# A change to a kernel

A Trainium2 kernel in raw Bass. Each change is traced through the code before it is run; then its result is given, and at the end why.

## The inputs

From the reference program:

~~~python
kernel_name = 'mk_adj_ffn_d2_adj_r2_6a599c'
~~~

The reference program's inputs, by name, type and shape:

~~~text
x: float32 [128, 128, 128]
adj: int32 [128, 128, 128]
L0_gnn_W: float32 [128, 128]
L0_gnn_a_1: float32 [128, 1]
L0_gnn_a_2: float32 [128, 1]
L0_gnn_a_12: float32 [128, 128]
L0_gnn_W_1: float32 [128, 128]
L0_gnn_W_2: float32 [128, 128]
L0_ffn_gate_w: float32 [128, 8]
L0_ffn_gate_b: float32 [8]
L0_ffn_w1: float32 [8, 128, 512]
L0_ffn_b1: float32 [8, 512]
L0_ffn_w2: float32 [8, 512, 128]
L0_ffn_b2: float32 [8, 128]
L1_gnn_W: float32 [128, 128]
L1_gnn_a: float32 [2, 128]
L1_gnn_bias: float32 [128]
L1_ffn_W_gat: float32 [128, 16]
L1_ffn_att_src: float32 [4, 4]
L1_ffn_att_dst: float32 [4, 4]
L1_ffn_b_gat: float32 [16]
L1_ffn_ln_gamma: float32 [16]
L1_ffn_ln_beta: float32 [16]
L1_ffn_W1: float32 [4, 128, 256]
L1_ffn_b1: float32 [4, 256]
L1_ffn_W2: float32 [4, 256, 128]
L1_ffn_b2: float32 [4, 128]
L1_ffn_edge_index: int32 [2, 524288]
~~~

## The kernel

This version passes the check below. Parts that the changes do not touch are left out, as marked.

~~~python
import math
from contextlib import ExitStack
import concourse.bass as bass
from concourse import mybir
ALU = mybir.AluOpType
ACT = mybir.ActivationFunctionType
F32 = mybir.dt.float32
BF16 = mybir.dt.bfloat16
I32 = mybir.dt.int32
U32 = mybir.dt.uint32
AX_X = mybir.AxisListType.X
P = 128
GRAPHS = NODES = FEAT = 128
PER = 4
GROUPS = GRAPHS // PER
WIDE = PER * FEAT
EPS = 1e-5
SLOPE = 0.2
TOKENS = GRAPHS * NODES
# ... lines 20 to 34 left out
SEARCHES = 2 * NODES
# ... lines 36 to 39 left out
TAB = ROW + HEADS
# ... lines 41 to 45 left out
UNIT = 4
# ... lines 47 to 56 left out
def ge(engine, semaphore, value):
    if isinstance(value, int) and value <= 0:
        return
    engine.wait_ge(semaphore, value)
def across(ap, n):
    return bass.AP(ap.tensor, 0, [[0, P], [1, n]])
def pipeline(engine, first, step, total=GROUPS, after=0):
    for n in range(first, 4):
# ... lines 65 to 70 left out
def live(n, total=GROUPS):
    return not isinstance(n, int) or 0 <= n < total
# ... lines 73 to 75 left out
        last = act.activation(out[:, u, :], x[:, bass.ds(b, 1), :].rearrange("p o f -> p (o f)"), ACT.Identity,
                              bias=shift[:, bass.ds(b, 1)], scale=rstd[:, bass.ds(b, 1)])
    return last
def bn(dve, stats, x, g):
    for v in range(PER):
        q = g * PER + v
        last = dve.bn_stats(stats[:, bass.ds(q, 1), :].rearrange("p o s -> p (o s)"), x[:, bass.ds(q, 1), :].rearrange("p o f -> p (o f)"))
    return last
class Norm:
    def __init__(self, sem, tag, stats, scratch, rstd, shift):
        self.made, self.rooted, self.done = (sem(f"norm_{n}_{tag}") for n in ("step", "root", "done"))
        self.stats, self.scratch, self.rstd, self.shift = stats, scratch, rstd, shift
    def dve_before_root(self, dve):
        s, t = self.scratch, self.stats
        even, odd = t[:, :, 1], t[:, :, 4]
        dve.tensor_tensor(s[:, 0, :], even, odd, ALU.subtract).then_inc(self.made, 1)
        dve.wait_ge(self.made, 1)
        dve.scalar_tensor_tensor(s[:, 1, :], s[:, 0, :], 0.25, s[:, 0, :], ALU.mult, ALU.mult).then_inc(self.made, 1)
        dve.wait_ge(self.made, 2)
        dve.tensor_tensor(s[:, 0, :], t[:, :, 2], t[:, :, 5], ALU.add).then_inc(self.made, 1)
        dve.wait_ge(self.made, 3)
        dve.scalar_tensor_tensor(s[:, 2, :], s[:, 0, :], 1.0 / FEAT, s[:, 1, :], ALU.mult, ALU.add).then_inc(self.made, 1)
        dve.wait_ge(self.made, 4)
        dve.tensor_scalar(s[:, 2, :], s[:, 2, :], EPS, None, ALU.add).then_inc(self.made, 1)
    def act_root(self, act):
        act.wait_ge(self.made, 5)
        act.activation(self.scratch[:, 1, :], self.scratch[:, 2, :], ACT.Sqrt).then_inc(self.rooted, 1)
    def dve_behind_root(self, dve):
        s, t = self.scratch, self.stats
        dve.wait_ge(self.rooted, 1)
        dve.reciprocal(self.rstd[:, :], s[:, 1, :]).then_inc(self.made, 1)
        dve.tensor_tensor(s[:, 0, :], t[:, :, 1], t[:, :, 4], ALU.add).then_inc(self.made, 1)
        dve.wait_ge(self.made, 7)
        dve.scalar_tensor_tensor(self.shift[:, :], s[:, 0, :], -0.5, self.rstd[:, :], ALU.mult, ALU.mult).then_inc(self.done, 1)
class Attention:
    def __init__(self, sem, layer, x, masked, stats, rstd, shift, ident, w, view, small, banks, masked_s, key_made):
        def s(name):
            return sem(f"g{layer}_{name}")
        self.first = layer == 0
        self.x, self.masked, self.stats, self.rstd, self.shift, self.ident, self.w = x, masked, stats, rstd, shift, ident, w
        self.sides = 2 if self.first else 1
        self.feat, self.featT = view(0, 2, PER, FEAT), view(1024, 2, PER, NODES)
        self.right = view(2048, 4, PER, self.sides, FEAT)
        self.queries = view(6144, 2, PER, NODES)
        self.low, self.score = view(7168, PER, NODES), view(7680, 2, PER, NODES)
        self.probs, self.probsT = view(8704, 2, PER, NODES), view(9728, PER, NODES)
        self.out, self.under, self.grown = view(10240, PER, FEAT), view(10752, PER, FEAT), view(11264, PER, FEAT)
# ... lines 123 to 128 stand in the diff
        self.scored, self.low_s, self.score_s, self.below_s, self.exped, self.probs_turned, self.probsT_s, self.out_s = map(
            s, ("scored", "low", "score", "below", "exped", "probs_turned", "probsT", "out"))
        self.shared, self.held, self.under_s, self.grown_s, self.elu, self.updated, self.stats_s = map(
            s, ("shared", "held", "under", "grown", "elu", "updated", "stats"))
        self.masked_s = masked_s
    def act(self, act):
        pipeline(act, -4, lambda n, u: self.act_step(act, n, u), after=1)
    def act_step(self, act, n, u):
            m, b, a, f = n - 1, n + 2, n + 3, n + 4
            if live(n):
# ... lines 139 to 145 stand in the diff
            if live(m) and self.first:
                act.wait_ge(self.held, m + 1)
                act.activation(self.under[:, :, :], self.out[:, :, :], ACT.Relu, scale=-1.0).then_inc(self.under_s, 1)
            if live(a):
                act.wait_ge(self.turned, a + 1)
                ge(act, self.scored, a - 1)
                act.activation(self.featT[:, (u + 3) % 2, :, :], self.b_featT[:, :, :], ACT.Copy).then_inc(self.featT_s, 1)
            if live(m) and self.first:
                act.wait_ge(self.under_s, m + 1)
                ge(act, self.updated, m)
                act.activation(self.grown[:, :, :], self.under[:, :, :], ACT.Exp, scale=-1.0).then_inc(self.grown_s, 1)
            if live(f):
                ge(act, self.turned, f - 1)
                normalise(act, self.feat[:, (u + 4) % 2, :, :], self.x, self.rstd, self.shift, f).then_inc(self.normed, 1)
            if live(b):
                act.wait_ge(self.below_s, b + 1)
                ge(act, self.probs_turned, b - 1)
                for v in range(PER):
                    last = act.activation(self.probs[:, (u + 2) % 2, v, :], self.score[:, (u + 2) % 2, v, :], ACT.Exp,
                                          bias=self.below[:, (u + 2) % 2, v:v + 1])
                last.then_inc(self.exped, 1)
            if live(a) and self.first:
                act.wait_ge(self.asked, a + 1)
                ge(act, self.scored, a - 1)
                act.activation(self.queries[:, (u + 3) % 2, :, :], self.b_queries[:, :, :], ACT.Identity, bias=self.w["key_side"]).then_inc(self.queries_s, 1)
                act.wait_ge(self.righted, a + 1)
                ge(act, self.held, a - 3)
                act.activation(self.right[:, (u + 3) % 4, :, :, :], self.b_right[:, :, :, :], ACT.Copy).then_inc(self.right_s, 1)
    def pe(self, pe):
        pipeline(pe, -3, lambda n, u: self.pe_step(pe, n, u))
    def pe_step(self, pe, n, u):
            w = self.w
            b, a = n + 2, n + 3
            if live(n):
                pe.wait_ge(self.exped, n + 1)
                ge(pe, self.probsT_s, n)
                for v in range(PER):
                    last = pe.transpose(self.b_probsT[:, v, :], self.probs[:, u % 2, v, :], self.ident)
# ... lines 184 to 190 stand in the diff
                if self.first:
# ... lines 192 to 201 stand in the diff
                pe.wait_ge(self.normed, a + 1)
                ge(pe, self.featT_s, a)
                for v in range(PER):
                    last = pe.transpose(self.b_featT[:, v, :], self.feat[:, (u + 3) % 2, v, :], self.ident)
                last.then_inc(self.turned, 1)
            if live(n):
                pe.wait_ge(self.probsT_s, n + 1)
                pe.wait_ge(self.right_s, n + 1)
                ge(pe, self.held if self.first else self.updated, n)
                for v in range(PER):
                    pe.matmul(self.b_sum[:, 0, v:v + 1], self.probsT[:, v, :], w["ones"], start=True, stop=True)
                    last = pe.matmul(self.b_near[:, v, :], self.probsT[:, v, :], self.right[:, u, v, 0, :], start=True, stop=True)
                last.then_inc(self.out_s, 1)
            if live(a):
                f = self.featT[:, (u + 3) % 2, :, :]
                pe.wait_ge(self.featT_s, a + 1)
                if self.first:
                    ge(pe, self.queries_s, a)
                    pe.matmul(self.b_queries[:, :, :], w["bilinear"], f, start=True, stop=True).then_inc(self.asked, 1)
                ge(pe, self.right_s, a)
# ... lines 222 to 227 stand in the diff
        dve.wait_ge(self.out_s, m + 1)
        dve.reciprocal(self.share[:, :], self.b_sum[:, 0, 0:PER]).then_inc(self.shared, 1)
        dve.wait_ge(self.shared, m + 1)
        for v in range(PER):
            if self.first:
                last = dve.scalar_tensor_tensor(self.out[:, v, :], self.b_near[:, v, :], self.share[:, v:v + 1], self.right[:, m % 4, v, 1, :],
                                                ALU.mult, ALU.add)
            else:
                q = self.x[:, m * PER + v, :]
                last = dve.scalar_tensor_tensor(q, self.b_near[:, v, :], self.share[:, v:v + 1], q, ALU.mult, ALU.add)
        last.then_inc(self.held if self.first else self.updated, 1)
# ... lines 239 to 247 stand in the diff
        if not live(a):
            return
        dve.wait_ge(self.righted, a + 1)
        ge(dve, self.out_s, a - 3)
        dve.tensor_tensor(self.right[:, a % 4, :, 0, :], self.b_right[:, :, 0, :],
                          self.w["bias"].unsqueeze(1).to_broadcast([P, PER, FEAT]), ALU.add).then_inc(self.right_s, 1)
    def dve_updated(self, dve, m):
        if not live(m):
            return
        mine = self.x[:, m * PER:(m + 1) * PER, :]
        if self.first:
            dve.wait_ge(self.grown_s, m + 1)
            dve.scalar_tensor_tensor(self.out[:, :, :], self.grown[:, :, :], -1.0, self.out[:, :, :], ALU.add, ALU.max).then_inc(self.elu, 1)
            dve.wait_ge(self.elu, m + 1)
            dve.tensor_tensor(mine, mine, self.out[:, :, :], ALU.add).then_inc(self.updated, 1)
        dve.wait_ge(self.updated, m + 1)
        bn(dve, self.stats, self.x, m).then_inc(self.stats_s, 1)
class Projection:
    def __init__(self, sem, tag, x, rstd, shift, ident, weight, cols, into, view, banks, lo=0, turned_in=(0, 1), put_in=(2, 3)):
        self.feat, self.featT = view(lo, 2, PER, FEAT), view(lo + 1024, 2, PER, NODES)
        self.b_featT, self.b_out = ([banks[:, k, :].rearrange("p (v i) -> p v i", v=PER) for k in pair] for pair in (turned_in, put_in))
        self.ahead = len(set(turned_in))
        self.normed, self.turned, self.featT_s, self.projected, self.kept = (
            sem(f"{tag}_{n}") for n in ("normed", "turned", "featT", "projected", "kept"))
        self.x, self.rstd, self.shift, self.ident, self.weight, self.cols, self.into = x, rstd, shift, ident, weight, cols, into
    def act(self, act):
        pipeline(act, -2, lambda n, u: self.act_step(act, n, u))
    def act_step(self, act, n, u):
            a, f = n + 1, n + 2
            if live(a):
                act.wait_ge(self.turned, a + 1)
                ge(act, self.projected, a - 1)
                act.activation(self.featT[:, (u + 1) % 2, :, :], self.b_featT[(u + 1) % 2][:, :, :], ACT.Copy).then_inc(self.featT_s, 1)
            if live(f):
                ge(act, self.turned, f - 1)
                normalise(act, self.feat[:, u % 2, :, :], self.x, self.rstd, self.shift, f).then_inc(self.normed, 1)
    def pe(self, pe):
        pipeline(pe, -1, lambda n, u: self.pe_step(pe, n, u))
    def pe_step(self, pe, n, u):
            a = n + 1
            if live(a):
                pe.wait_ge(self.normed, a + 1)
                ge(pe, self.featT_s, a - self.ahead + 1)
                for v in range(PER):
                    last = pe.transpose(self.b_featT[(u + 1) % 2][:, v, :], self.feat[:, (u + 1) % 2, v, :], self.ident)
                last.then_inc(self.turned, 1)
            if live(n):
                pe.wait_ge(self.featT_s, n + 1)
                ge(pe, self.kept, n - self.ahead + 1)
                for v in range(PER):
                    last = pe.matmul(self.b_out[u % 2][:, v, 0:self.cols], self.featT[:, u % 2, v, :], self.weight, start=True, stop=True)
                last.then_inc(self.projected, 1)
    def dve(self, dve, n):
        dve.wait_ge(self.projected, n + 1)
        dve.tensor_scalar(self.into[:, n * PER:(n + 1) * PER, :], self.b_out[n % 2][:, :, 0:self.cols], 1.0, None, ALU.mult).then_inc(self.kept, 1)
def front(nc, sem, a, x, stats, scratch, rstd, shift, masked, tab, W, fills, ident, ones, upto, row_id, wanted, counted, found,
          keys_dram, slots_dram, rows_dram, edges_dram, ids_dram, table_dram):
    with ExitStack() as ctx:
        def sb(name, shape, dt=F32):
            return ctx.enter_context(nc.sbuf_tensor(name, shape, dt))
        ping, pong = sb("sort_ping", [P, COLS]), sb("sort_pong", [P, COLS])
        sense, bits = sb("sort_sense", [P, 14]), sb("sort_bits", [P, 8], I32)
        zeros = sb("zeros", [P, CLEAR])
        adjacent = sb("adjacent", [P, ADJ_SLOTS, WIDE], I32)
        arena = sb("arena", [P, ARENA])
        row_ids, counts, coarse = sb("row_ids", [P, SEARCHES], U32), sb("counts", [P, SEARCHES]), sb("coarse", [P, FAN])
        send = sb("send", [P, GRAPHS], U32)
        mark, mark_i = sb("mark", [P, GRAPHS, 2]), sb("mark_i", [P, GRAPHS], I32)
        token_of = sb("token_of", [P, 4, PER], U32)
        att_small = sb("att_small", [P, 16])
        gate_w, gate_b = sb("gate_w", [P, EXPERTS]), sb("gate_b", [P, EXPERTS])
        gat_w, att, att_part = sb("gat_w", [P, TAB]), sb("att", [P, 2, GAT]), sb("att_part", [P, 2, GAT])
        b1, b2 = sb("b1", [P, 2, HC]), sb("b2", [1, 2, FEAT])
        banks = ctx.enter_context(nc.psum_tensor("banks", [P, 8, 512], F32))
        def view(lo, *shape):
            flat = arena[:, lo:lo + math.prod(shape)]
            names = "abcde"[:len(shape)]
            return flat.rearrange(f"p ({' '.join(names)}) -> p {' '.join(names)}", **dict(zip(names, shape)))
        edges_in, x_in, gate_in, gat_in, gat_made, key_made = (sem(n) for n in ("edges_in", "x_in", "gate_in", "gat_in", "gat_made", "key_made"))
        zeroed, slots_clear, cleared, masked_s = (sem(n) for n in ("zeroed", "slots_clear", "cleared", "masked"))
        adj_in = [sem(f"adj_in{c}") for c in range(ADJ_SLOTS)]
        made, half_ready, turned, copied, sorted_s, keys_out, ids_s, ids_out = (
            sem(f"sort_{n}") for n in ("step", "half_ready", "turned", "copied", "sorted", "keys_out", "ids", "ids_out"))
        norms = [Norm(sem, tag, stats, scratch, rstd, shift) for tag in ("gnn0", "x0", "gnn1")]
        first_stats = sem("first_stats")
        att0 = Attention(sem, 0, x, masked, stats, rstd, shift, ident,
# ... lines 334 to 340 stand in the diff
        gate = Projection(sem, "gate", x, rstd, shift, ident, gate_w[:, :], EXPERTS, logits, view, banks)
        LAG, CHUNK = 12, GROUPS // 4
        gat = Projection(sem, "gat", x, rstd, shift, ident, gat_w[:, :], TAB, tab, view, banks, 4096, (1, 1), (3, 3))
        gat_norms = []
        for c in range(GROUPS // CHUNK):
            cols = slice(c * CHUNK * PER, (c + 1) * CHUNK * PER)
            gat_norms.append(Norm(sem, f"gat{c}", stats[:, cols, :], scratch[:, :, cols], rstd[:, cols], shift[:, cols]))
        tabled = sem("tabled")
        grown, chosen, tot, scan, work = (view(lo, GRAPHS, EXPERTS) for lo in (3072, 4096, 5120, 6144, 7168))
        best, prob, pos, base, kept = (view(8192 + k * GRAPHS, GRAPHS) for k in range(5))
        order = view(8832, 2, EXPERTS)
        order_i = view(8848, 2, EXPERTS).bitcast(I32)
        incl, total = (banks[:, k:k + 2, :].rearrange("p b (n e) -> p (b n) e", e=EXPERTS) for k in (4, 2))
        route, exped, ranked, ordered, routed = (sem(f"route_{n}") for n in ("step", "exp", "ranked", "order", "done"))
        sent_feat = view(8944, 2, PER, SLOT)
        sent_normed, sent = sem("sent_normed"), (sem("sent_even"), sem("sent_odd"))
        STEPS = EXPERTS * SLOT_GROUPS
        w1, w2 = view(9984, 2, HIDDEN), view(11008, 2, HC, FEAT)
        RING = 5
        rows = [view(7168 + k * PER * SLOT, PER, SLOT) for k in range(RING)]
        rowsT, hid, res = view(1024, 2, WIDE), view(2048, 2, HC, WIDE), view(6144, 2, PER, FEAT)
        b_rowsT = banks[:, 0, :].rearrange("p (r i) -> p r i", r=PER)
        b_hid, b_res = banks[:, 1:4, :], banks[:, 4:6, :].rearrange("p u (r i) -> p u r i", r=PER)
        w_in, res_out = ((sem(f"x0_{n}_even"), sem(f"x0_{n}_odd")) for n in ("w", "out"))
        rows_in = [sem(f"x0_rows{k}") for k in range(RING)]
        rows_turned, rowsT_s, hid_mm, hid_s, res_mm, res_s = (sem(f"x0_{n}") for n in ("turned", "rowsT", "hid_mm", "hid", "res_mm", "res"))
        slots_v = slots_dram.rearrange("(k p r) d -> k p r d", p=P, r=PER)
        tokens_v = rows_dram.rearrange("(b i) d -> i b d", i=NODES)
        token_s, marked, unwritten = sem("x0_token"), sem("marked"), sem("unwritten")
        got = view(0, 2, PER, FEAT)
        came, added, got_stats = (sem("got_even"), sem("got_odd")), sem("got_added"), sem("got_stats")
        BATCH, SEARCH = 8, 8
        def rank_views():
            free = from_to["sorted"][1]
            def part_of(lo, *shape):
                names = "abcd"[:len(shape)]
                return free[:, lo:lo + math.prod(shape)].rearrange(f"p ({' '.join(names)}) -> p {' '.join(names)}", **dict(zip(names, shape)))
            hot_node = free[:, 0:BATCH * P].bitcast(BF16).rearrange("p (u c j) -> p u c j", u=2, c=BATCH)
            hot_graph = free[:, BATCH * P:3 * BATCH * P].bitcast(BF16).rearrange("p (u c j) -> p u c j", u=2, c=BATCH)
            lo = 3 * BATCH * P
            return (hot_node, hot_graph, part_of(lo, 3 * P), part_of(lo + 3 * P, 3 * P).bitcast(I32), part_of(lo + 6 * P, 2, FAN),
                    part_of(lo + 7 * P, 2, FAN).bitcast(I32))
        held, whole, below = (adjacent[:, c, 0:2 * P].bitcast(F32) for c in range(3))
        b_held, b_upto, b_whole = (banks[:, k, 0:2 * P] for k in (0, 1, 2))
        span_s, rank, hot, counted_s, summed, ranked_s = (sem(f"rank_{n}") for n in ("span", "step", "hot", "counted", "summed", "done"))
        flat_adj = adjacent[:, :, :].rearrange("p c f -> p (c f)").bitcast(F32)
        fetched = flat_adj[:, 0:2 * SEARCH * FAN].rearrange("p (u c f) -> p u c f", u=2, c=SEARCH)
        before = flat_adj[:, 2 * SEARCH * FAN:3 * SEARCH * FAN].rearrange("p (c f) -> p c f", c=SEARCH)
# ... lines 389 to 399 left out
        def clear(sp, table, done):
            flat = table.rearrange("(p r) d -> p (r d)", p=P)
            width = math.gcd(flat.shape[1], CLEAR)
            for c in range(clears(table)):
                part = flat[:, c * CLEAR * REPEAT:min((c + 1) * CLEAR * REPEAT, flat.shape[1])].rearrange("p (r w) -> p r w", w=width)
                sp.dma_start(part, zeros[:, 0:width].unsqueeze(1).to_broadcast(list(part.shape))).then_inc(done, 16)
        @block.vector
        def _(dve):
# ... lines 408 to 501 left out
            dve.tensor_tensor(att_part[:, :, :], att[:, :, :], gat_w[:, 0:GAT].unsqueeze(1).to_broadcast([P, 2, GAT]), ALU.mult).then_inc(gat_made, 1)
# ... lines 503 to 505 left out
            for g in range(GROUPS):
                bn(dve, stats, x, g).then_inc(first_stats, 1)
            dve.wait_ge(first_stats, GROUPS)
# ... lines 509 to 511 left out
            for n in range(-2, GROUPS + 1):
# ... lines 513 to 516 left out
            dve.wait_ge(att0.stats_s, GROUPS)
# ... lines 518 to 520 left out
            for n in range(GROUPS):
# ... lines 522 to 524 left out
            asked = [0]
            def link2(ins):
                ins.then_inc(route, 1)
                asked[0] += 1
                dve.wait_ge(route, asked[0])
            def wide(ap):
                return ap.unsqueeze(2).to_broadcast([P, GRAPHS, EXPERTS])
            def each(ap):
                return ap.unsqueeze(1).to_broadcast([P, GRAPHS, EXPERTS])
            dve.wait_ge(gate.kept, GROUPS)
# ... lines 535 to 546 left out
            dve.wait_ge(exped, 1)
# ... lines 548 to 560 left out
            link2(dve.tensor_scalar(kept[:, :], pos[:, :], float(CAPACITY), None, ALU.is_lt))
            link2(dve.scalar_tensor_tensor(base[:, :], pos[:, :], float(CAPACITY - 1), base[:, :], ALU.min, ALU.add))
            link2(dve.tensor_tensor(mark[:, :, 1], prob[:, :], kept[:, :], ALU.mult))
            link2(dve.tensor_scalar(kept[:, :], kept[:, :], -float(1 << 20), float(1 << 20), ALU.mult, ALU.add))
            link2(dve.tensor_tensor(base[:, :], base[:, :], kept[:, :], ALU.add))
# ... lines 566 to 581 left out
            link(dve.tensor_scalar(part_i[:, 0, :], coarse[:, :].bitcast(I32), LOG_NODES, NODES - 1, ALU.logical_shift_right, ALU.bitwise_and))
# ... lines 583 to 586 left out
            for c in range(FAN // BATCH):
                ge(dve, counted_s, c - 1)
                cols = slice(c * BATCH, (c + 1) * BATCH)
                dve.tensor_tensor(hot_node[:, c % 2, :, :], span[:, 0:P].unsqueeze(1).to_broadcast([P, BATCH, P]),
                                  part[:, 0, cols].unsqueeze(2).to_broadcast([P, BATCH, P]), ALU.is_equal).then_inc(hot, 1)
                dve.tensor_tensor(hot_graph[:, c % 2, :, :], span[:, P:3 * P].unsqueeze(1).to_broadcast([P, BATCH, 2 * P]),
                                  part[:, 1, cols].unsqueeze(2).to_broadcast([P, BATCH, 2 * P]), ALU.is_equal).then_inc(hot, 1)
# ... lines 594 to 601 left out
            link(dve.tensor_tensor_scan(below[:, :], ones[:, 0:1].to_broadcast([P, 2 * P]), whole[:, :], 0.0, ALU.mult, ALU.add))
# ... lines 603 to 608 left out
            while joined < GROUPS:
                combine(joined)
                joined += 1
            dve.wait_ge(got_stats, GROUPS)
# ... lines 613 to 615 left out
            def search():
# ... lines 617 to 620 left out
                dve.tensor_tensor(before[:, :, :], fetched[:, n % 2, :, :],
                                  wanted[:, cols].unsqueeze(2).to_broadcast([P, SEARCH, FAN]), ALU.is_lt).then_inc(compared, 1)
# ... lines 623 to 625 left out
            for n in range(-3, GROUPS + 1):
                att1.dve_held(dve, n - 1)
                att1.dve_scores(dve, n + 2)
                att1.dve_biased(dve, n + 3)
                att1.dve_updated(dve, n - 1)
                if n >= CHUNK and n % CHUNK == 0:
                    dve.wait_ge(att1.stats_s, n)
# ... lines 633 to 635 left out
                if n >= LAG:
                    gat.dve(dve, n - LAG)
# ... lines 638 to 648 left out
            for n in range(GROUPS + 1 - LAG, GROUPS):
                gat.dve(dve, n)
# ... lines 651 to 656 left out
        def _(sp):
# ... lines 658 to 664 left out
            for c in range(GROUPS):
                ge(sp, masked_s, c - ADJ_SLOTS + 1)
# ... lines 667 to 673 left out
            for s in sent:
                sp.wait_ge(s, 8 * PER * GROUPS)
            for n in range(STEPS):
                ge(sp, res_s, n - RING + 1)
# ... lines 678 to 680 left out
            for n in range(GROUPS):
                ge(sp, added, n - 1)
# ... lines 683 to 690 left out
            table_v = table_dram.rearrange("(b i) c -> i b c", i=NODES)
            for c in range(GROUPS // CHUNK):
                cols = slice(c * CHUNK * PER, (c + 1) * CHUNK * PER)
                sp.wait_ge(gat.kept, (c + 1) * CHUNK)
                sp.dma_start(table_v[:, cols, :], tab[:, cols, :]).then_inc(tabled, 16)
            sp.wait_ge(tabled, 16 * (GROUPS // CHUNK))
        @block.tensor
        def _(pe):
            def there_or_back(n):
                pe.wait_ge(half_ready, n + 1)
                for k in range(4):
                    ge(pe, copied, 4 * n + k - 1)
                    for v in range(PER):
                        blk = n % 2 * BLOCKS // 2 + k * PER + v
                        last = pe.transpose(banks[:, 6 + k % 2, v * P:(v + 1) * P], from_to[n][0][:, blk * P:(blk + 1) * P], ident)
# ... lines 706 to 720 left out
            def turn_rows(m):
                pe.wait_ge(rows_in[m % RING], 16 * (m // RING + 1))
                ge(pe, rowsT_s, m)
                for r in range(PER):
                    last = pe.transpose(b_rowsT[:, r, :], rows[m % RING][:, r, 0:FEAT], ident)
                last.then_inc(rows_turned, 1)
            def hidden(m):
                e = m // SLOT_GROUPS
                pe.wait_ge(w_in[e % 2], 64 * (e // 2 + 1))
                pe.wait_ge(rowsT_s, m + 1)
                for c in range(HC):
                    at = m * HC + c
                    ge(pe, hid_s, at - 2)
                    pe.matmul(b_hid[:, at % 3, :], w1[:, e % 2, c * P:(c + 1) * P], rowsT[:, m % 2, :], start=True, stop=True).then_inc(hid_mm, 1)
            def results(n):
                e = n // SLOT_GROUPS
                pe.wait_ge(hid_s, (n + 1) * HC)
                ge(pe, res_s, n - 1)
                pe.matmul(b_res[:, n % 2, :, :], ones[0:1, :], b2[:, e % 2, :].unsqueeze(1).to_broadcast([1, PER, FEAT]), start=True, stop=False)
                for r in range(PER):
                    for c in range(HC):
                        last = pe.matmul(b_res[:, n % 2, r, :], hid[:, n % 2, c, r * P:(r + 1) * P], w2[:, e % 2, c, :], start=False,
                                         stop=(r == PER - 1 and c == HC - 1))
                last.then_inc(res_mm, 1)
            turn_rows(0)
            turn_rows(1)
            hidden(0)
            turns(1, 0)
            for n in range(STEPS):
                if n + 2 < STEPS:
                    turn_rows(n + 2)
                if n + 1 < STEPS:
                    hidden(n + 1)
                results(n)
                for level in range(1, LEVELS):
                    if THERE_AFTER[level] == n:
                        turns(level, 0)
                    if BACK_AFTER[level] == n:
                        turns(level, 1)
            hot_node, hot_graph = rank_views()[0:2]
            for c in range(FAN):
                pe.wait_ge(hot, c // BATCH * 2 + 2)
                last = pe.matmul(b_held, hot_node[:, c // BATCH % 2, c % BATCH, :], hot_graph[:, c // BATCH % 2, c % BATCH, :],
                                 start=(c == 0), stop=(c == FAN - 1))
                if c % BATCH == BATCH - 1:
                    last.then_inc(counted_s, 1)
            pe.wait_ge(rank, 1)
            pe.matmul(b_upto, upto[:, :], held[:, :], start=True, stop=True).then_inc(summed, 1)
            pe.matmul(b_whole, ones[:, :], held[:, :], start=True, stop=True).then_inc(summed, 1)
            pe.wait_ge(ranked_s, 1)
# ... lines 771 to 776 stand in the diff
            def there_or_back(n):
                for k in range(4):
                    at = n % 2 * HALF + k * 512
                    act.wait_ge(turned, 4 * n + k + 1)
                    act.activation(from_to[n][1][:, at:at + 512], banks[:, 6 + k % 2, :], ACT.Copy).then_inc(copied, 1)
            def turns(level, half):
                for h in (0, 1):
                    there_or_back(4 * level + 2 * half + h)
            norms[0].act_root(act)
            act.wait_ge(norms[0].done, 1)
            att0.act(act)
            norms[1].act_root(act)
            act.wait_ge(norms[1].done, 1)
            gate.act(act)
            act.wait_ge(route, 4)
            act.activation(grown[:, :, :], work[:, :, :], ACT.Exp).then_inc(exped, 1)
            for n in range(GROUPS):
                if n >= 2:
                    act.wait_ge(sent[n % 2], 16 * PER * (n // 2))
                normalise(act, sent_feat[:, n % 2, :, 0:FEAT], x, rstd, shift, n)
                if n == 0:
                    act.wait_ge(routed, 1)
                act.activation(sent_feat[:, n % 2, :, FEAT:SLOT], mark[:, n * PER:(n + 1) * PER, :], ACT.Copy).then_inc(sent_normed, 1)
                if n == FIRST_THERE:
                    turns(0, 0)
                if n == FIRST_BACK:
                    turns(0, 1)
            def copy_rows(m):
                act.wait_ge(rows_turned, m + 1)
                ge(act, hid_mm, (m - 1) * HC)
                act.activation(rowsT[:, m % 2, :], b_rowsT[:, :, :].rearrange("p r i -> p (r i)"), ACT.Copy).then_inc(rowsT_s, 1)
                if m >= 4:
                    act.wait_ge(res_out[m % 2], 16 * PER * ((m - 4) // 2 + 1))
                act.activation(token_of[:, m % 4, :].unsqueeze(2), rows[m % RING][:, :, FEAT:FEAT + 1], ACT.Copy, bias=float(NO_TOKEN), scale=-1.0).then_inc(token_s, 1)
            def grow(n):
                e = n // SLOT_GROUPS
                act.wait_ge(w_in[e % 2], 64 * (e // 2 + 1))
                ge(act, res_mm, n - 1)
                for c in range(HC):
                    at = n * HC + c
                    act.wait_ge(hid_mm, at + 1)
                    act.activation(hid[:, n % 2, c, :], b_hid[:, at % 3, :], ACT.Relu, bias=b1[:, e % 2, c:c + 1]).then_inc(hid_s, 1)
            def result(n):
                act.wait_ge(res_mm, n + 1)
                if n >= 2:
                    act.wait_ge(res_out[n % 2], 16 * PER * (n // 2))
                for r in range(PER):
                    last = act.activation(res[:, n % 2, r, :], b_res[:, n % 2, r, :], ACT.Copy, scale=rows[n % RING][:, r, FEAT + 1:SLOT])
# ... lines 825 to 841 left out
            for n in range(-4, GROUPS + LAG):
                att1.act_step(act, n, n % 4)
# ... lines 844 to 846 left out
                gat.act_step(act, n - LAG, n % 4)
        @block.gpsimd
        def _(pool):
            pool.memset(zeros[:, :], 0.0).then_inc(zeroed, 1)
            flat = masked[:, :, :].rearrange("p b j -> p (b j)")
            for c in range(GROUPS):
# ... lines 853 to 857 left out
            pool.iota(mark_i[:, :], [[-NODES, GRAPHS]], base=NO_TOKEN, channel_multiplier=-1).then_inc(ordered, 1)
# ... lines 859 to 867 left out
            for n in range(GROUPS):
# ... lines 869 to 893 left out
def edges_and_experts1(nc, sem, a, x, rstd, shift, node, found, counted, source_ids, row_id, table_dram, edges_dram, out, ident, ones):
    E = TOP_EXPERTS
    SPAN = UNIT * NODES
    ROOT_GUESS = float(0x5F3759DF)
    with ExitStack() as ctx:
        def sb(name, shape, dt=F32):
            return ctx.enter_context(nc.sbuf_tensor(name, shape, dt))
        def ps(name, shape):
            return ctx.enter_context(nc.psum_tensor(name, shape, F32))
# ... lines 903 to 907 left out
        reached, through, plan_f = sb("reached", [P, UNITS]), sb("through", [P, 4]), sb("plan_f", [P, 4])
# ... lines 909 to 921 left out
        mean, var, root, half, first = (sb(f"gat_{n}", [P, UNIT]) for n in ("mean", "var", "root", "half", "first"))
        s4, one, rank, w_taken = (sb(n, [P, UNIT, E]) for n in ("s4", "gates", "rank", "w_taken"))
        equals, ahead, earlier = sb("equals", [P, UNIT, E, E]), sb("ahead", [P, UNIT, E, E]), sb("earlier", [P, E, E])
# ... lines 925 to 927 left out
        feat, featT = sb("x1_feat", [P, UNIT, FEAT]), sb("x1_featT", [P, SPAN])
# ... lines 929 to 937 left out
        step_s, scored, exped, gap_s, gap_exped = (sem(f"w_{n}") for n in ("step", "scored", "exped", "gap", "gap_exped"))
        normed, turned, featT_s, hid_mm, hid_s, hid_free, res_mm, res_free, summed, out_done = (sem(f"x1_{n}") for n in (
            "normed", "turned", "featT", "hid_mm", "hid", "hid_free", "res_mm", "res_free", "summed", "out_done"))
# ... lines 941 to 957 left out
        def _(dve):
# ... lines 959 to 1015 left out
            def heads(ap):
                return ap.unsqueeze(2).to_broadcast([P, GRAPHS, HEADS])
# ... lines 1018 to 1021 left out
            link(dve.scalar_tensor_tensor(S, S, SLOPE, S, ALU.mult, ALU.max))
            dve.wait_ge(consts_in, 64)
            link(dve.tensor_tensor(C, to, last_node[:, GAT:ROW].unsqueeze(1).to_broadcast([P, GRAPHS, HEADS]), ALU.add))
            link(dve.scalar_tensor_tensor(C, C, SLOPE, C, ALU.mult, ALU.max))
# ... lines 1026 to 1032 left out
            link(dve.tensor_tensor(earlier[:, :, :], pref[:, :].unsqueeze(1).to_broadcast([P, E, E]),
                                   pref[:, :].unsqueeze(2).to_broadcast([P, E, E]), ALU.is_gt))
# ... lines 1035 to 1040 left out
            link(dve.tensor_tensor(acc[:, :, :].rearrange("p n (h e) -> p n h e", h=HEADS), rows_h,
                                   S.unsqueeze(3).to_broadcast([P, GRAPHS, HEADS, E]), ALU.mult))
            link(dve.tensor_tensor(wide[:, :, :].rearrange("p n (h e) -> p n h e", h=HEADS), last_h.unsqueeze(1).to_broadcast([P, GRAPHS, HEADS, E]),
                                   C.unsqueeze(3).to_broadcast([P, GRAPHS, HEADS, E]), ALU.mult))
# ... lines 1045 to 1052 left out
            def per16(ap):
                return ap.unsqueeze(2).to_broadcast([P, UNIT, GAT])
            def each16(ap):
                return ap.unsqueeze(1).to_broadcast([P, UNIT, GAT])
            def per4(ap):
                return ap.unsqueeze(2).to_broadcast([P, UNIT, E])
            def turn(came, unit, theirs, after):
# ... lines 1060 to 1071 left out
                step(dve.tensor_tensor(sc[:, :, :, :], w[:, :, :, GAT:ROW], node[:, mine, ROW:TAB].unsqueeze(2).to_broadcast(FULL), ALU.add))
                step(dve.tensor_tensor(hide[:, :, :], order[:, :].unsqueeze(1).to_broadcast([P, UNIT, WINDOW]),
                                       left[:, theirs].unsqueeze(2).to_broadcast([P, UNIT, WINDOW]), ALU.is_ge))
                settle()
                step(dve.scalar_tensor_tensor(flat, flat, SLOPE, flat, ALU.mult, ALU.max))
                step(dve.tensor_scalar(left[:, theirs], left[:, theirs], -float(WINDOW), None, ALU.add))
                settle()
                step(dve.scalar_tensor_tensor(sc[:, :, :, :], hide[:, :, :].unsqueeze(3).to_broadcast(FULL), -BIG, sc[:, :, :, :], ALU.mult, ALU.add))
# ... lines 1080 to 1088 left out
                step(dve.tensor_tensor(sc[:, :, :, :], sc[:, :, :, :], newtop[:, :, :].unsqueeze(2).to_broadcast(FULL), ALU.subtract))
                settle()
                dve.tensor_scalar(top[:, mine, :], newtop[:, :, :], 1.0, None, ALU.mult).then_inc(scored, 1)
                take(dve, exped, 2)
                dve.tensor_tensor(msg[:, :, :, :].rearrange("p t k (h e) -> p (t k) h e", h=HEADS),
                                  w_flat[:, :, 0:GAT].rearrange("p k (h e) -> p k h e", h=HEADS),
                                  sc[:, :, :, :].rearrange("p t k h -> p (t k) h").unsqueeze(3).to_broadcast([P, UNIT * WINDOW, HEADS, E]),
# ... lines 1096 to 1100 left out
                step(dve.tensor_tensor(a4, a4, fade[:, :, :].unsqueeze(3).to_broadcast([P, UNIT, HEADS, E]), ALU.mult))
# ... lines 1102 to 1109 left out
                then(dve.tensor_tensor(A.rearrange("p n (h e) -> p n h e", h=HEADS), acc[:, mine, :].rearrange("p n (h e) -> p n h e", h=HEADS),
                                       whole[:, :, :].unsqueeze(3).to_broadcast([P, UNIT, HEADS, E]), ALU.mult))
# ... lines 1112 to 1128 left out
                other, own = s4[:, :, :].unsqueeze(2).to_broadcast(FACES), s4[:, :, :].unsqueeze(3).to_broadcast(FACES)
                step(dve.tensor_tensor(equals[:, :, :, :], other, own, ALU.is_equal))
                step(dve.tensor_tensor(ahead[:, :, :, :], other, own, ALU.is_gt))
                step(dve.tensor_reduce(first[:, :], s4[:, :, :], AX_X, ALU.max))
                settle()
                dve.tensor_tensor(w_taken[:, :, :], s4[:, :, :], per4(first[:, :]), ALU.subtract).then_inc(gap_s, 1)
                then(dve.tensor_tensor(equals[:, :, :, :], equals[:, :, :, :], earlier[:, :, :].unsqueeze(1).to_broadcast(FACES), ALU.mult))
# ... lines 1136 to 1139 left out
                then(dve.tensor_reduce(first[:, :], one[:, :, :], AX_X, ALU.add))
                then(dve.reciprocal(first[:, :], first[:, :]))
                step(dve.tensor_tensor(one[:, :, :], one[:, :, :], per4(first[:, :]), ALU.mult))
# ... lines 1143 to 1233 left out
        def _(act):
# ... lines 1235 to 1244 left out
            def turn(mine, before):
# ... lines 1246 to 1251 left out
                act.activation(featT[:, :], b_featT[:, :, :].rearrange("p v i -> p (v i)"), ACT.Copy).then_inc(featT_s, 1)
# ... lines 1253 to 1258 left out
                take(act, scored, 1)
                act.activation(sc[:, :, :, :], sc[:, :, :, :], ACT.Exp).then_inc(exped, 1)
                act.activation(fade[:, :, :], fade[:, :, :], ACT.Exp).then_inc(exped, 1)
# ... lines 1262 to 1272 left out
        def _(pe):
# ... lines 1274 to 1280 left out
            pe.transpose(b_most, most[:, :].to_broadcast([P, P]), ident).then_inc(shifted, 1)
# ... lines 1282 to 1284 left out
            for c in range(4):
                last = pe.transpose(b_plan[:, c, :], plan_f[:, c:c + 1].to_broadcast([P, P]), ident)
            last.then_inc(turned_plan, 1)
            pe.wait_ge(weights_in, 64)
            def turn():
# ... lines 1290 to 1293 left out
                take(pe, featT_s, 1)
                for c in range(E * HC1):
                    if c >= 2:
                        pe.wait_ge(hid_s, c - 1)
                    pe.matmul(b_hid[:, c % 2, :], w1[:, c // HC1, c % HC1 * P:(c % HC1 + 1) * P], featT[:, :], start=True, stop=True).then_inc(hid_mm, 1)
                take(pe, res_free, 1)
                take(pe, hid_s, E * HC1)
                for e in range(E):
                    pe.matmul(b_res[:, e, :, :], ones[0:1, :], b2[0:1, e, :].unsqueeze(1).to_broadcast([1, UNIT, FEAT]), start=True, stop=False)
# ... lines 1303 to 1313 left out
def build(nc, a, out):
# ... lines 1315 to 1320 left out
    with ExitStack() as top:
# ... lines 1322 to 1330 left out
        def keep(name, shape, dt=F32):
            return top.enter_context(nc.sbuf_tensor(name, shape, dt))
# ... lines 1333 to 1345 left out
        W = {n: keep(n, [P, k]) for n, k in (("bilinear", P), ("key_col", 1), ("query_row0", P), ("both0", 2 * P),
                                             ("query_row1", P), ("key_row1", P), ("other1", P), ("bias1", P))}
        with ExitStack() as ctx:
            def sb(name, shape, dt=F32):
                return ctx.enter_context(nc.sbuf_tensor(name, shape, dt))
# ... lines 1351 to 1357 left out
            def _(sp):
                for to, of in ((w0T, a["gnn0_wT"]), (a12, a["gnn0_a12"]), (cols0, a["gnn0_a"]), (w1, a["gnn1_w"]), (cols1, a["gnn1_aT"]),
                               (W["both0"][:, 0:P], a["gnn0_w2"]), (W["both0"][:, P:2 * P], a["gnn0_w1"]), (W["other1"], a["gnn1_wT"]), (W["bias1"], across(a["gnn1_bias"], P))):
                    sp.dma_start(to[:, :], of).then_inc(loaded, 16)
            @block.gpsimd
            def _(pool):
# ... lines 1364 to 1366 left out
                for c in (0, 1):
                    pool.iota(wanted[:, c * GRAPHS:(c + 1) * GRAPHS].bitcast(I32), [[NODES, GRAPHS]], base=0,
# ... lines 1369 to 1384 left out
            def _(dve):
# ... lines 1386 to 1394 left out
                dve.tensor_copy(W["key_col"][:, :], vec[:, 0:1])
                dve.tensor_copy(W["query_row0"][:, :], vec[:, 1:2].to_broadcast([P, P]))
                dve.tensor_copy(W["query_row1"][:, :], vec[:, 2:3].to_broadcast([P, P]))
                dve.tensor_copy(W["key_row1"][:, :], vec[:, 3:4].to_broadcast([P, P]))
                dve.wait_ge(drawn, 6)
                for layer, fill in enumerate((-9e15, -1e12)):
                    dve.tensor_scalar(fills[:, layer, :], ident[:, :], fill / SLOPE, None, ALU.mult)
                dve.wait_ge(prod, 4)
                dve.tensor_copy(W["bilinear"][:, :], ps[:, 1, 0:P])
        masked = keep("masked", [P, GRAPHS, NODES], BF16)
        tab = masked[:, :, :].rearrange("p b j -> p (b j)").bitcast(F32)[:, 0:GRAPHS * TAB].rearrange("p (n c) -> p n c", c=TAB)
        front(nc, sem, a, x, stats, scratch, rstd, shift, masked, tab, W, fills, ident[:, :], ones, upto, row_id[:, :], wanted, counted[:, :], found,
# ... lines 1407 to 1409 left out
_OUTS = [((GRAPHS, NODES, FEAT), "float32")]
def kernel(**inputs):
# ... lines 1412 to 1453 left out
    out = nc.dram_tensor("out_dram", (NODES, GRAPHS, FEAT), _mybir.dt.from_np(_np.dtype(dtype)), kind="ExternalOutput").ap()
# ... lines 1455 to 1457 left out
~~~

## The check

Each version is built for the chip and then run in the instruction-level simulator with its race detector on. The run must end, and the outputs must be finite and agree with the reference within bounds. A version can fail by a data race, a semaphore race, a deadlock, NaN or inf, wrong values, a read of memory that it has not written, or a refusal by the build. The simulator fills memory that was never written with NaN and refuses most reads of bytes that still belong to an earlier tile.

## Change 1, to the kernel above

~~~diff
--- before.py
+++ after.py
@@ -123,6 +123,7 @@
         self.below, self.share = small[:, 0:2 * PER].rearrange("p (u v) -> p u v", u=2), small[:, 2 * PER:3 * PER]
         self.b_featT, self.b_queries, self.b_probsT, self.b_score, self.b_near, self.b_sum = (
             banks[:, k, :].rearrange("p (v i) -> p v i", v=PER) for k in (0, 1, 4, 5, 6, 7))
+        self.query, self.b_query = small[:, 3 * PER:4 * PER], banks[:, 3, 64:64 + PER]
         self.b_right = banks[:, 2:2 + self.sides, :].rearrange("p b i -> p (b i)").rearrange("p (v s i) -> p v s i", v=PER, s=self.sides)
         self.normed, self.turned, self.featT_s, self.asked, self.queries_s, self.righted, self.right_s = map(
             s, ("normed", "turned", "featT", "asked", "queries", "righted", "right"))
@@ -139,7 +140,7 @@
                 act.wait_ge(self.probs_turned, n + 1)
                 ge(act, self.out_s, n)
                 act.activation(self.probsT[:, :, :], self.b_probsT[:, :, :], ACT.Copy).then_inc(self.probsT_s, 1)
-            if live(b):
+            if live(b) and self.first:
                 act.wait_ge(self.scored, b + 1)
                 ge(act, self.score_s, b)
                 act.activation(self.low[:, :, :], self.b_score[:, :, :], ACT.Copy, scale=SLOPE).then_inc(self.low_s, 1)
@@ -184,7 +185,7 @@
                 last.then_inc(self.probs_turned, 1)
             if live(b):
                 f = self.featT[:, (u + 2) % 2, :, :]
-                ge(pe, self.score_s, b)
+                ge(pe, self.score_s if self.first else self.low_s, b)
                 if self.first:
                     pe.wait_ge(self.masked_s, b + 1)
                 pe.matmul(self.b_score[:, :, :], w["fill"], self.masked[:, bass.ds(b * PER, PER), :], start=True, stop=False)
@@ -192,10 +193,9 @@
                     pe.wait_ge(self.queries_s, b + 1)
                 else:
                     pe.wait_ge(self.featT_s, b + 1)
-                    pe.matmul(self.b_score[:, :, :], w["key_side"], f, start=False, stop=False)
-                for v in range(PER):
-                    if self.first:
-                        pe.matmul(self.b_score[:, v, :], self.queries[:, (u + 2) % 2, v, :], f[:, v, :], start=False, stop=False)
+                    last = pe.matmul(self.b_score[:, :, :], w["key_side"], f, start=False, stop=True)
+                for v in range(PER if self.first else 0):
+                    pe.matmul(self.b_score[:, v, :], self.queries[:, (u + 2) % 2, v, :], f[:, v, :], start=False, stop=False)
                     last = pe.matmul(self.b_score[:, v, :], f[:, v, :], w["query_side"], start=False, stop=(v == PER - 1))
                 last.then_inc(self.scored, 1)
             if live(a):
@@ -222,6 +222,14 @@
                 for v in range(PER):
                     last = pe.matmul(self.b_right[:, v, :, :], f[:, v, :], w["other"], start=True, stop=True)
                 last.then_inc(self.righted, 1)
+    def pe_query(self, pe, a):
+        if not live(a):
+            return
+        pe.wait_ge(self.featT_s, a + 1)
+        ge(pe, self.queries_s, a)
+        for v in range(PER):
+            last = pe.matmul(self.b_query[:, v:v + 1], self.featT[:, a % 2, v, :], self.w["query_side"], start=True, stop=True)
+        last.then_inc(self.asked, 1)
     def dve_held(self, dve, m):
         if not live(m):
             return
@@ -239,9 +247,20 @@
     def dve_scores(self, dve, b):
         if not live(b):
             return
-        dve.wait_ge(self.low_s, b + 1)
-        ge(dve, self.exped, b - 1)
-        dve.tensor_tensor(self.score[:, b % 2, :, :], self.b_score[:, :, :], self.low[:, :, :], ALU.max).then_inc(self.score_s, 1)
+        if self.first:
+            dve.wait_ge(self.low_s, b + 1)
+            ge(dve, self.exped, b - 1)
+            dve.tensor_tensor(self.score[:, b % 2, :, :], self.b_score[:, :, :], self.low[:, :, :], ALU.max).then_inc(self.score_s, 1)
+        else:
+            dve.wait_ge(self.asked, b + 1)
+            dve.tensor_copy(self.query[:, :], self.b_query).then_inc(self.queries_s, 1)
+            dve.wait_ge(self.queries_s, b + 1)
+            dve.wait_ge(self.scored, b + 1)
+            dve.tensor_tensor(self.low[:, :, :], self.b_score[:, :, :], self.query[:, :].unsqueeze(2).to_broadcast([P, PER, NODES]),
+                              ALU.add).then_inc(self.low_s, 1)
+            dve.wait_ge(self.low_s, b + 1)
+            ge(dve, self.exped, b - 1)
+            dve.scalar_tensor_tensor(self.score[:, b % 2, :, :], self.low[:, :, :], SLOPE, self.low[:, :, :], ALU.mult, ALU.max).then_inc(self.score_s, 1)
         dve.wait_ge(self.score_s, b + 1)
         dve.tensor_reduce(self.below[:, b % 2, :], self.score[:, b % 2, :, :], AX_X, ALU.max, negate=True).then_inc(self.below_s, 1)
     def dve_biased(self, dve, a):
@@ -334,7 +353,7 @@
                          {"bilinear": W["bilinear"][:, :], "key_side": W["key_col"][:, :], "query_side": W["query_row0"][:, :],
                           "other": W["both0"][:, :], "fill": fills[:, 0, :], "ones": ones[:, 0:1]}, view, att_small, banks, masked_s, key_made)
         att1 = Attention(sem, 1, x, masked, stats, rstd, shift, ident,
-                         {"key_side": W["key_row1"][:, :], "query_side": W["query_row1"][:, :],
+                         {"key_side": W["key_row1"][:, :], "query_side": W["query_row1"][:, 0:1],
                           "bias": W["bias1"][:, :], "other": W["other1"][:, :], "fill": fills[:, 1, :], "ones": ones[:, 0:1]},
                          view, att_small, banks, masked_s, key_made)
         logits = view(2048, GRAPHS, EXPERTS)
@@ -771,6 +790,8 @@
             pe.wait_ge(gat_made, 2)
             for n in range(-3, GROUPS + LAG):
                 att1.pe_step(pe, n, n % 4)
+                ge(pe, gat.kept, n - LAG)
+                att1.pe_query(pe, n + 3)
                 gat.pe_step(pe, n - LAG, n % 4)
         @block.scalar
         def _(act):
~~~

### Trace

1. The diff, hunk by hunk.
- `Attention.__init__`: adds `query = small[:, 12:16]` and `b_query = banks[:, 3, 64:68]`.
- `act_step`: the `low` copy now runs only for layer 0.
- `pe_step`, score: layer 1 waits on `low_s`. It closes bank 5 with the `key_side` matmul, and its per-v query matmuls are gone.
- `pe_query`: four one-column matmuls into bank 3. It waits on `featT_s` and `queries_s` and increments `asked`.
- `dve_scores`: for layer 1, copies `b_query`, adds it to `b_score` into `low`, then takes the leaky max. It increments `queries_s`, `low_s` and `score_s`.
- `att1` weights: `query_side` becomes one column.
- Tensor loop: `ge(pe, gat.kept, n - LAG)` and `pe_query(pe, n + 3)` go between `att1.pe_step` and `gat.pe_step`.

2. Small buffer. `below` holds columns 0:8, `share` 8:12, `query` 12:16 of `att_small` [P,16]. No overlap, and it ends exactly at 16.

3. Arithmetic. Previously `f[:, v, :]` as lhsT against the 128-wide `query_side` gave each row i a constant q[i]. Now `b_query[:, v]` is f.T times one column, the same q[i], broadcast over j by the add. `scalar_tensor_tensor(low, SLOPE, low, mult, max)` is max(0.2x, x). The fill is already divided by SLOPE, so masked entries keep their value. Values agree up to rounding.

4. Legality and flags. The add has one PSUM input (`b_score`) and one SBUF input. The matmul has rhs [P,1], lhsT [P,128] and out [P,1] in one bank. In bank 5 the fill matmul starts the group and `key_side` covers the same columns with `stop=True`. In bank 3 every query matmul and every gat matmul is a complete start-and-stop group, so clearing bits there loses no partial sum. `tab` fits inside `masked` (128*TAB*4 <= 32768 bytes), so TAB <= 64. Gat writes v*128 to v*128+TAB, which never covers columns 64:68. The bytes are disjoint; the bank is shared.

5. Are `low`, `query` and `featT` protected? `low_s` in layer 1 is incremented by Vector alone, since the Scalar block is skipped. PE at b waits `low_s >= b`, so bank 5 was read for b-1. Vector waits `queries_s >= b+1` before reading `query` and `low_s >= b+1` before reading `low`. The previous `score_s` wait precedes rewriting `low`. Scalar rewrites `featT[a%2]` for a+2 after `scored >= a+1`. That score matmul is issued one PE trip after `pe_query(a)`, and the Trainium skill's TensorE page states matmuls complete in program order. Closed.

6. Could the new waits deadlock? Trip n=-3: `pe_query(0)` needs `featT_s >= 1`, from Scalar's copy after the transposes of that trip; `queries_s` needs 0. Trip n=10: `pe_query(13)` needs `queries_s >= 13`, the copy for b=12 in Vector trip 10. That copy needs `asked >= 13` from PE trip 9, and `out_s >= 10` from PE trip 9 in `dve_held(9)`. Trip n=20: `gat.kept >= 8` is `gat.dve(7)` in Vector trip 19, fed by the gat matmul of PE trip 19. At n=43, `kept >= 31` equals the wait that `gat.pe_step(31)` already makes. No cycle in the printed lines. The chunk norms' Scalar placement is left out.

7. Bank 3 in mid-run: can PE write it while Vector reads? PE trip 20 runs `ge(kept, 8)`, `pe_query(23)`, then gat matmul 8.
- Query write 23 against the Vector read in `gat.dve(7)`: `kept >= 8` orders it.
- Query write 23 against copy 22: `queries_s >= 23` orders it. Gat matmul 8 follows that wait, so copy 22 is finished before it too.
- Gat matmul 8 against copy 23: copy 23 is in Vector trip 21, after `gat.dve(8)` in trip 20, which waited `projected >= 9`. Ordered.
The first gat matmul, in trip 12, behaves alike: `pe_query(15)` waits for copy 14, and copy 15 follows `gat.dve(0)`.

8. The tail. The ordering of a gat matmul behind the preceding copy comes from the `queries_s` wait inside a live `pe_query`. The last live one is `pe_query(31)` in PE trip 28; in trip 29 `pe_query(32)` returns at `if not live(a)`. Copy 31 runs in Vector trip 29 (`dve_scores(31)`). Gat matmul 17 runs in PE trip 29 and writes bank 3. Which wait puts one before the other?
- PE trip 29 waits: `exped >= 30` (score 29, Vector trip 27), `low_s >= 31` (b=30, Vector trip 28), layer 1's `featT_s >= 32` (Scalar trip 28), `right_s >= 30` (trip 26), `updated >= 29`, `gat.kept >= 17` (`gat.dve(16)`, Vector trip 28).
- `updated >= 29` is incremented by `dve_held(28)` in Vector trip 29, just before `dve_scores(31)`. It does not cover the copy.
- Gat waits: `normed >= 19`, `featT_s >= 18` twice. These come from Scalar trip 28, whose `below_s >= 31` is Vector trip 28. `probsT_s >= 30` is the first copy of Scalar trip 29 and needs only PE work.
- The other direction: before copy 31 Vector waits `out_s >= 29` (PE trip 28) and `asked >= 32` (PE trip 28). The next `projected` wait, 18, is in `gat.dve(17)`, after the copy.
Nothing orders the Vector read `tensor_copy(self.query, self.b_query)` of group 31 with the PE write to `b_out` of gat step 17.

9. Does the byte separation save it? All partitions and one bank are common. The Trainium skill's PSUM page says a PE write and a Vector read in one bank and quadrant collide even at disjoint columns, and asks for a guard by bank. In likely timing the copy starts right after `dve_held(28)`, while PE still has eight matmuls and four gat transposes to do. The overlap is therefore unlikely in time, but it is not excluded by any semaphore.

10. Later tail trips. In PE trip 30 `updated >= 30` comes from `dve_held(29)` in Vector trip 30, after copy 31. Gat matmul 18 onward is ordered, so only one pair is exposed.

11. Earlier owners of bank 3. `b_hid` used banks 1:4. Its Scalar reads precede PE's later `results` through `hid_s`, well before the layer-1 loop. Closed.

12. Weighing. Values, legality, byte ownership and progress all close. The one fault is the unordered bank-3 pair at trip 29, a bank conflict between PE's gat matmul 17 and Vector's copy of query 31. The forecast is a data race of the bank kind. The doubt is whether it is met, since the two are far apart in likely time.

Verdict before the run: it fails with a data race (chance of passing: 45 in 100).

### Result

The version failed with a data race.

~~~text
PsumBankConflict: PSUM bank conflict (core 0): PE WRITE(banks) and the earlier DVE READ(banks) both use PSUM bank 3, partitions 0-31, and nothing orders them: the earlier instruction is DVE instruction #2115 and engine PE is only synchronized with DVE instructions through #2114.
Prior Instruction I-3480 : DVE TensorCopy wait:S[g1_asked]>=32 out=[dt.float32@att_small_set+12:[[16, 128], [1, 4]]] in=[dt.float32@banks_set+1600:[[4096, 128], [1, 4]]]  update:S[g1_queries]++1
Current Instruction I-8155 :  PE Matmult wait:S[gat_kept]>=17 out=[dt.float32@banks_set+1536:[[4096, 128], [1, 24]]] in=[dt.float32@gat_w_set:[[24, 128], [1, 24]], dt.float32@arena_set+5632:[[12032, 128], [1, 128]]] start_tensor_calc=True stop_tensor_calc=True tile_size=(128, 128) tile_position=(0, 0) 
~~~

## Trying a fix

Step 8 found this fault. The message's prior `DVE TensorCopy`, on `g1_asked>=32`, is copy 31 at `banks_set+1600`; the current `PE Matmult`, on `gat_kept>=17`, is gat matmul 17 at `banks_set+1536`. A repair must make PE wait for `queries_s >= 32` in trip 29.

~~~diff
--- before.py
+++ after.py
@@ -793,4 +793,5 @@
                 ge(pe, gat.kept, n - LAG)
                 att1.pe_query(pe, n + 3)
+                ge(pe, att1.queries_s, min(n + 3, GROUPS))
                 gat.pe_step(pe, n - LAG, n % 4)
         @block.scalar
~~~

In trip 29 the new wait asks for 32, so copy 31 ends before gat matmul 17. Live trips repeat the count `pe_query` already awaited, and later ones keep 32, which is the last count. Copy 31 needs only `asked >= 32` and `out_s >= 29`, both from PE trip 28, so no printed wait closes a cycle. The remaining risk is a later fault that the stop at trip 29 hid, likely small. Chance of passing: 89 in 100.

The patched version passed the check.

The run confirms that the order missing in trip 29 was the fault; the patched version was not run on a chip. It cures it and keeps the change, giving up only the freedom of gat step 17 to run beside copy 31. "A repair must" is too strong: `low_s >= 32` also follows that copy. "Copy 31 needs only" omits the earlier waits of Vector, among them `projected >= 17` and `righted >= 32` in Vector trip 28, both also from PE trip 28.

## Why change 1 failed

The rule comes from the message and from the Trainium skill's PSUM page: a PE write and a Vector read need ordering by bank and quadrant, even at disjoint columns. Before the change only gat used bank 3 in this loop, since layer 1 has `sides` = 1, and `gat.kept` ordered its own reads. On a chip an actual overlap raises the error and can corrupt the copied query.

The trace in hindsight. Step 8 decided it: it followed the `queries_s` wait to its last live call and named the exposed pair, which the message confirms. The bound TAB <= 64 in step 4 holds; the message prints 24 columns. The doubt in steps 9 and 12, whether the pair would be met, is settled: the checker asks for an order and does not need an overlap in time. The patched version ran to its end, which supports step 6 on progress, as its added wait asks for a new count only after the last live query. Step 6 left the chunk norms' Scalar placement open, as it is not printed.

To carry over. When a new user shares a PSUM bank with an older one and its ordering wait sits inside a helper that returns early, walk the drain trips after its last live call and check what still orders the older user's write behind the last read.
